# Moving the down projection of the last dense expert phase from split fp16 products to plain fp32 products

A Trainium2 kernel in raw Bass, reviewed for correctness before it was run.

## The reference

~~~python
import numpy as np
import jax
import jax.numpy as jnp
def _softmax(x, axis=-1):
    return jax.nn.softmax(x, axis=axis)
def _gelu(x):
    return jax.nn.gelu(x, approximate=True)
def _silu(x):
    return jax.nn.silu(x)
def _sigmoid(x):
    return jax.nn.sigmoid(x)
def _layernorm(x, axis=-1, eps=1e-05):
    m = jnp.mean(x, axis=axis, keepdims=True)
    v = jnp.var(x, axis=axis, keepdims=True)
    return (x - m) / jnp.sqrt(v + eps)
def _scatter_add(tgt, idx, src, axis=0):
    return tgt.at[idx].add(src)
def _segment_sum(src, seg, n):
    return jax.ops.segment_sum(src, seg, n)
kernel_name = 'mk_macaron_d1_jaxref_r8_ac37a9'
def setup_inputs(seed: int=0):
    np.random.seed(seed)
    _w = jnp.asarray
    def _L0_attn_setup():
        import jax, jax.numpy as jnp
        import numpy as np
        D_MODEL = 128
        NUM_HEADS = 16
        D_K = D_MODEL // NUM_HEADS
        BATCH, SEQ = (2, 256)
        key = jax.random.key(seed)
        k = jax.random.split(key, 5)
        std = np.sqrt(2.0 / (D_MODEL + D_MODEL)).astype(np.float32)
        return {'x': jax.random.normal(k[0], (BATCH, SEQ, D_MODEL), dtype=jnp.float32), 'WQ': jax.random.normal(k[1], (D_MODEL, D_MODEL), dtype=jnp.float32) * std, 'WK': jax.random.normal(k[2], (D_MODEL, D_MODEL), dtype=jnp.float32) * std, 'WV': jax.random.normal(k[3], (D_MODEL, D_MODEL), dtype=jnp.float32) * std, 'WO': jax.random.normal(k[4], (D_MODEL, D_MODEL), dtype=jnp.float32) * std}
    _L0_attn_in = _L0_attn_setup()
    def _L0_ffn_setup():
        import jax, jax.numpy as jnp
        import numpy as np
        B, T, D, H, E, TOPK = (2, 256, 128, 256, 8, 2)
        key = jax.random.key(seed)
        ks = jax.random.split(key, 5)
        s_in = 1.0 / np.sqrt(D)
        s_hid = 1.0 / np.sqrt(H)
        return {'x': jax.random.normal(ks[0], (B, T, D), dtype=jnp.float32), 'gate_w': jax.random.normal(ks[1], (E, D), dtype=jnp.float32) * s_in, 'w1': jax.random.normal(ks[2], (E, H, D), dtype=jnp.float32) * s_in, 'w2': jax.random.normal(ks[3], (E, D, H), dtype=jnp.float32) * s_hid, 'w3': jax.random.normal(ks[4], (E, H, D), dtype=jnp.float32) * s_in}
    _L0_ffn_in = _L0_ffn_setup()
    _d = {'L0_attn_x': _L0_attn_in['x'], 'L0_attn_WQ': _L0_attn_in['WQ'], 'L0_attn_WK': _L0_attn_in['WK'], 'L0_attn_WV': _L0_attn_in['WV'], 'L0_attn_WO': _L0_attn_in['WO'], 'L0_ffn_gate_w': _L0_ffn_in['gate_w'], 'L0_ffn_w1': _L0_ffn_in['w1'], 'L0_ffn_w2': _L0_ffn_in['w2'], 'L0_ffn_w3': _L0_ffn_in['w3']}
    _x0 = _d['L0_attn_x']
    _d['L0_attn_x'] = jax.random.normal(jax.random.fold_in(jax.random.key(seed), 1), (16, 256, 128), dtype=_x0.dtype)
    del _x0
    return _d
def reference(L0_attn_x, L0_attn_WQ, L0_attn_WK, L0_attn_WV, L0_attn_WO, L0_ffn_gate_w, L0_ffn_w1, L0_ffn_w2, L0_ffn_w3):
    def _L0_attn_ref(x, WQ, WK, WV, WO):
        import jax, jax.numpy as jnp
        import numpy as np
        D_MODEL = 128
        NUM_HEADS = 16
        D_K = D_MODEL // NUM_HEADS
        BATCH, SEQ = (2, 256)
        B, S, E = x.shape
        mask = jnp.where(jnp.triu(jnp.ones((S, S), dtype=bool), k=1), -jnp.inf, 0.0).astype(x.dtype)
        def heads(W):
            return (x @ W).reshape(B, S, NUM_HEADS, D_K).transpose(0, 2, 1, 3)
        Q, K, V = (heads(WQ), heads(WK), heads(WV))
        score = jnp.einsum('bhqd,bhkd->bhqk', Q, K) / jnp.sqrt(jnp.asarray(D_K, x.dtype))
        score = score + mask
        score = score - jnp.max(score, axis=-1, keepdims=True)
        score = jnp.exp(score)
        score = score / jnp.sum(score, axis=-1, keepdims=True)
        out = jnp.einsum('bhqk,bhkd->bhqd', score, V)
        out = out.transpose(0, 2, 1, 3).reshape(B, S, E)
        return out @ WO
    def _L0_ffn_ref(x, gate_w, w1, w2, w3):
        import jax, jax.numpy as jnp
        import numpy as np
        B, T, D, H, E, TOPK = (2, 256, 128, 256, 8, 2)
        b, t, d = x.shape
        flat = x.reshape(-1, d)
        probs = jax.nn.softmax(flat @ gate_w.T, axis=-1)
        weights, idx = jax.lax.top_k(probs, TOPK)
        weights = weights / jnp.sum(weights, axis=-1, keepdims=True)
        combine = jnp.sum(jax.nn.one_hot(idx, E, dtype=flat.dtype) * weights[..., None], axis=1)
        h1 = jnp.einsum('nd,ehd->neh', flat, w1)
        h3 = jnp.einsum('nd,ehd->neh', flat, w3)
        y = jnp.einsum('neh,edh->ned', jax.nn.silu(h1) * h3, w2)
        out = jnp.einsum('ned,ne->nd', y, combine)
        return out.reshape(b, t, d)
    x = L0_attn_x
    x = x + 0.5 * _L0_ffn_ref(_layernorm(x, axis=-1), L0_ffn_gate_w, L0_ffn_w1, L0_ffn_w2, L0_ffn_w3)
    x = x + _L0_attn_ref(_layernorm(x, axis=-1), L0_attn_WQ, L0_attn_WK, L0_attn_WV, L0_attn_WO)
    x = x + 0.5 * _L0_ffn_ref(_layernorm(x, axis=-1), L0_ffn_gate_w, L0_ffn_w1, L0_ffn_w2, L0_ffn_w3)
    return x
_drawn_inputs = setup_inputs
def setup_inputs(seed=0):
    import zlib
    import numpy as np
    out = dict(_drawn_inputs(seed))
    spreads = {}
    factors = {}
    for name, (base, spread) in spreads.items():
        noise = np.random.default_rng([zlib.crc32(name.encode()), seed]).standard_normal(out[name].shape)
        drawn = base * np.exp(spread * noise) if base else spread * noise
        out[name] = jnp.asarray(drawn.astype(out[name].dtype))
    for name, factor in factors.items():
        out[name] = (out[name] * factor).astype(out[name].dtype)
    return out
~~~

## The kernel before

This version passed the check below.

Parts that the change does not touch are left out, as marked.

~~~python
from contextlib import ExitStack
import numpy as np
import concourse.bass as bass
from concourse import mybir
F32 = mybir.dt.float32
F16 = mybir.dt.float16
BF16 = mybir.dt.bfloat16
I32 = mybir.dt.int32
ALU = mybir.AluOpType
ACT = mybir.ActivationFunctionType
AX = mybir.AxisListType
P = 128
D = 128
SEQ = 256
HEADS, DK = 16, 8
E, HID = 8, 256
TILES = 4
GTOK = TILES * P
CHUNKS = E * HID // P
LAG = 3
HG = 4
PAIRS = 8
HALF = 64
ORDER = (3, 0, 1, 2, 4, 5, 6, 7)
PARTS = 5
S_COLS = PARTS * HALF
WSCALE = 256.0
EPS = 1e-5
NEG = -1.0e30
MLIMIT = 60000.0
SM_SCALE = DK ** -0.5
SLOTS = 256
GROUPS = 8
ALL = GROUPS * TILES
R0 = (0, 16, 0, 16)
RT = (12, 16, 16, 10)
SETS, SECOND = 4, 2
D0 = (12, 26)
DT = (4, 6)
BLOCKS = tuple(n // 2 for n in DT)
NT = tuple((2 * n * P + E * (SLOTS - 1)) // SLOTS for n in RT)
NTMAX = max(NT)
RTMAX = max(RT)
ETILES = RTMAX * P // SLOTS
Y_TILE = tuple(sum(NT[:s]) for s in range(SETS))
Y_SECOND = Y_TILE[SECOND]
Y_DENSE = (0, E * BLOCKS[0])
U_TILE = tuple(y + E * BLOCKS[0] for y in Y_TILE)
U_SECOND = U_TILE[SECOND]
U_DENSE = (0, E * BLOCKS[0] + sum(NT))
U_END = U_DENSE[1] + E * BLOCKS[1]
T_DENSE = (0, BLOCKS[0])
A_TILE = tuple(sum(RT[:s]) for s in range(SETS))
D_H = 2
D_HID = 4
D_Y = 2
D_IO = 4
D_YG = 4
D_XT = 6
D_YW = 2
D_S = 1
D_ST = 1
D_PT = 4
D_O = 1
def freed(n):
    return n + 1
def done(n, depth=0):
    return n + 1 + depth
def build_macaron(nc, x_in, w_up1, w_up3, w_down, w_small, out, batches):
    groups = batches * SEQ // GTOK
    assert groups == GROUPS and batches == 2 * GROUPS
    rows = [n * SLOTS for n in NT]
    sorted_x = [nc.dram_tensor(f"sorted_x{k}", (rows[k], 2 * D), F16, kind="Internal").ap() for k in range(SETS)]
    qk_rows = [nc.dram_tensor(f"qk_rows{k}", (P, 4, GTOK), F16, kind="Internal").ap() for k in range(2)]
    sorted_y = [nc.dram_tensor(f"sorted_y{k}", (rows[k], D), F32, kind="Internal").ap() for k in range(SETS)]
    ctx = ExitStack()
    with ctx:
        def sb(name, shape, dt):
            return ctx.enter_context(nc.sbuf_tensor(name, shape, dt))
        def sem(name):
            return ctx.enter_context(nc.semaphore(name))
        X = sb("X", [P, groups * TILES * D], F32)
# ... lines 83 to 88 left out
        NSMALL = 4 * D + E
# ... lines 90 to 156 left out
        ol = sb("ol", [P, SEQ], F16)
        wstage = zc[:, :, :, :, :].rearrange("p a b c d -> p (a b c d)").bitcast(F32)[:, 0:12 * 512]\
            .rearrange("p (k n) -> p k n", n=512)
        taken = [0]
        def part_of(n, shape, dt=F16):
            size = n * int(np.prod(shape)) // (1 if dt is F32 else 2)
            cols = pt_flat[:, taken[0]:taken[0] + size]
            taken[0] += size
            assert taken[0] <= D_PT * 3 * 512
            if dt is not F32:
                cols = cols.bitcast(dt)
            if len(shape) == 1:
                return cols.rearrange("p (n a) -> p n a", n=n)
            return cols.rearrange("p (n a b) -> p n a b", n=n, a=shape[0])
        silu = part_of(D_H, [2 * SLOTS], F32)
        prod = part_of(D_H, [2 * SLOTS], F32)
        hidh = part_of(D_HID, [2 * SLOTS])
        hidl = part_of(D_HID, [2 * SLOTS])
        xd = part_of(2, [2, SLOTS])
        yw = ot[:, :, :, :].rearrange("p a b c -> p (a b c)")[:, 0:D_YW * 2 * D].rearrange("p (n a) -> p n a", n=D_YW)
        xt_first = part_of(D_XT, [2, SLOTS])
        xt_second = qksplit[:, :, :, :].rearrange("p a b c -> p (a b c)")[:, 0:D_XT * 2 * SLOTS]\
            .rearrange("p (n a b) -> p n a b", n=D_XT, a=2)
        bank = ctx.enter_context(nc.psum_tensor("bank", [P, 8, 512], F32))
        B_H1, B_H3, B_T = 0, 2, 5
        B_Y = 4, 7
        B_S, B_ST, B_O = 0, 2, 5
        B_M0, B_M1 = 6, 7
        t_bank = bank[:, B_T, 0:SLOTS].bitcast(F16)
        def y_half(n):
            return bank[:, B_Y[(n - (U_SECOND if n >= U_SECOND else 0)) % 2], 0:2 * D]
        def rt_bank(g):
            return bank[:, B_H1 + g % 2, :]
        def rg_bank(g):
            return bank[:, B_H3 + g % 2, 0:TILES * E]
        x_loaded = [sem(f"x_loaded{g}") for g in range(GROUPS)]
        small_loaded = sem("small_loaded")
        w_loaded = [sem(f"w_loaded{k}") for k in range(12)]
        w_hi = sem("w_hi")
        w_lo = sem("w_lo")
# ... lines 197 to 245 left out
        s_reduced = sem("s_reduced")
        m_combined = sem("m_combined")
        clamp_done = sem("clamp_done")
        m_placed = sem("m_placed")
        st_ready = sem("st_ready")
        exp_done = sem("exp_done")
        pv_done = sem("pv_done")
        o_copied = sem("o_copied")
        m1_ready = sem("m1_ready")
        m1_freed = sem("m1_freed")
        oh_done = sem("oh_done")
        ol_done = sem("ol_done")
        rden_done = sem("rden_done")
        on_done = sem("on_done")
        x_attn = sem("x_attn")
        qk_stored = sem("qk_stored")
        zc_done = [sem("zc_done0"), sem("zc_done1")]
        vaug_set = sem("vaug_set")
        zc_set = sem("zc_set")
        out_done = sem("out_done")
        held = sem("held")
        def hold(eng, what, value):
            eng.wait_ge(what, value)
            eng.sem_inc(held, 1)
        def no_use(eng, use, count):
            if count is m1_freed:
                eng.wait_ge(m1_freed, use)
                eng.wait_ge(m1_ready, use + 1)
            eng.sem_inc(count, 1)
        CONSTS = 22
        block = ctx.enter_context(nc.Block())
        M0_ATT = 2
        FIRST = 10
        ROUTED = FIRST
        assert batches == FIRST + 6
        def m0_route(g):
            return M0_ATT + (6 * g + 15 if g < 4 else (40, 43, 45, 48)[g - 4])
# ... lines 283 to 306 left out
        EARLY = 2 * TILES + 1
        ADD_STEPS = RT[1] // 2
        GATHERS = ([(0, t, k) for t in range(RT[0]) for k in range(2)],
# ... lines 310 to 321 left out
        AHEAD = 4
# ... lines 323 to 338 left out
        def _(sp):
            xv = x_in.rearrange("(t p) d -> p t d", p=P)
            Xv = X[:, :].rearrange("p (t d) -> p t d", d=D)
            for g in range(groups):
                sp.dma_start(Xv[:, g * TILES:(g + 1) * TILES, :], xv[:, g * TILES:(g + 1) * TILES, :])\
                    .then_inc(x_loaded[g], 16)
                if g == 0:
                    sp.dma_start(wsmall_f[:, :], w_small).then_inc(small_loaded, 16)
            def fill(k):
                sp.dma_start(sorted_x[k].rearrange("(t p) d -> p t d", p=P),
                             zeros[:, :].unsqueeze(1).broadcast_to([P, rows[k] // P, 2 * D])).then_inc(zeroed[k], 16)
            sp.wait_ge(consts, 1)
            fill(0)
            for m in range(4):
# ... lines 353 to 360 left out
            def blank_keys():
                sp.wait_ge(w_lo, 13)
                for par in range(2):
                    for side, what in ((0, zeros), (1, ones_h)):
                        sp.dma_start(zc[:, par, side].rearrange("p a b -> p (a b)").rearrange("p (n c) -> p n c", c=2 * D),
                                     what[:, :].unsqueeze(1).broadcast_to([P, 16, 2 * D])).then_inc(zc_set, 16)
            sp.wait_ge(consts, 18)
            blank_values()
            blank_keys()
            def load(s, i):
                x, loaded, _ = x_place(s, i)
                if tile_before(s, i) is not None:
                    sp.wait_ge(h3_ready, done(tile_before(s, i)))
                sp.dma_start_transpose(x, sorted_x[s][i * SLOTS:(i + 1) * SLOTS, :]).then_inc(loaded, 16)
            def store(s, i):
                y, _ = y_place(s, i)
                sp.wait_ge(y_copied, done(Y_TILE[s] + i, D_Y))
                sp.dma_start(sorted_y[s][i * SLOTS:(i + 1) * SLOTS, :].rearrange("(u p) d -> p u d", p=P), yb[:, y])\
                    .then_inc(y_stored[y], 16)
            def keep_products(g, par):
                hold(sp, m0_freed, m0_use(g, 2) + 1)
                for half in range(2):
                    if not isinstance(g, int) or g > 1:
                        hold(sp, zc_done[half], 48 * (g - 1))
                sp.dma_start(qk_rows[par], qksplit[:, par]).then_inc(qk_stored, 16)
            def stack_row(par, half, r, side):
                src = qk_rows[par].rearrange("(h i) c t -> i c h t", i=2 * DK)
                pairs = slice(4 * half, 4 * half + 4)
                part = ((1, 2), (1, 3), (0, 2))[r][side]
                sp.dma_start(zc[r:P:8, par, side, pairs, :], src[:, part, pairs, :]).then_inc(zc_done[half], 16)
            def stack(g, par, half):
                hold(sp, qk_stored, 16 * (g + 1))
# ... lines 393 to 413 left out
            def experts(tiles, beside=None, first_loads=lambda s, i: -D_XT):
                for k in range(-D_XT, len(tiles)):
                    for j, (s, i) in enumerate(tiles):
                        if max(j - D_XT, first_loads(s, i)) == k:
                            if i == 0:
                                sp.wait_ge(scattered[s], 16 * 2 * RT[s])
                            load(s, i)
                    if k >= LAG:
                        store(*tiles[k - LAG])
                    if beside:
                        beside(k)
                for tile in tiles[-LAG:]:
                    store(*tile)
            def first_groups(k):
                if k == 21:
                    keep_products(0, 0)
                if k == 24:
                    sp.wait_ge(consts, CONSTS)
                    sp.wait_ge(zc_set, 64)
                    hold(sp, qk_stored, 16)
                if 24 <= k < 36:
                    n = k - 24
                    stack_row(0, n // 6, n // 2 % 3, n % 2)
            def second_set(s, i):
                return Y_TILE[s] - 2 + i // 3 if s > 0 else -D_XT
            experts([(s, i) for s in range(SECOND) for i in range(NT[s])], first_groups, second_set)
            keep_products(1, 1)
            place_max(0, 0)
            for half in range(2):
                stack(1, 1, half)
            for b in range(batches):
                step(b, b % 4, b // 2)
                if b in (2, 4):
                    fill(1 + b // 2)
            experts([(s, i) for s in (2, 3) for i in range(NT[s])])
            ov = out.rearrange("(t p) d -> p t d", p=P)
            def finished(t, n):
                sp.dma_start(ov[:, t:t + n, :], Xv[:, t:t + n, :]).then_inc(out_done, 16)
            def dense_finished(m):
                sp.wait_ge(y_added, done(Y_DENSE[1] + E * m + E - 1, D_Y))
                finished(D0[1] + 2 * m, 2)
            def routed_finished(s, t, n):
                sp.wait_ge(x_sum, 2 * (A_TILE[s] + t + n))
                finished(R0[s] + t, n)
            for t in range(0, 12, TILES):
                routed_finished(2, t, TILES)
            dense_finished(0)
            routed_finished(2, 12, TILES)
            routed_finished(3, 0, TILES)
            dense_finished(1)
            routed_finished(3, 4, TILES)
            routed_finished(3, 8, 2)
            dense_finished(2)
            sp.wait_ge(out_done, 16 * 10)
        @block.gpsimd
        def _(pool):
# ... lines 470 to 479 left out
            def routing_constants():
                ps.iota(rank[:, :, :], pattern=[[0, ALL], [-1, E]], base=E, channel_multiplier=0,
                        allow_small_or_imprecise_dtypes=True).then_inc(consts, 1)
                ps.memset(ones_b[:, :], 1.0).then_inc(consts, 1)
                ps.memset(earlier[:, :], 1.0).then_inc(consts, 1)
                ps.memset(chosen[:, RTMAX, :], 0.0).then_inc(consts, 1)
                ps.memset(before[:, :, :], 1.0).then_inc(consts, 1)
                ps.iota(bounds[:, :, :], pattern=[[0, E], [SLOTS, ETILES]], base=0, channel_multiplier=0,
                        allow_small_or_imprecise_dtypes=True).then_inc(consts, 1)
                ps.iota(tile_no[:, :, :], pattern=[[1, NTMAX], [0, E - 1]], base=0, channel_multiplier=0,
                        allow_small_or_imprecise_dtypes=True).then_inc(consts, 1)
                pool.wait_ge(consts, 13)
                ps.affine_select(out=earlier[:, :], in_=earlier[:, :], compare_op=ALU.is_ge, fill=0.0,
# ... lines 493 to 529 left out
            FREE = 12
            def batch_pace(b, u):
                pool.wait_ge(st_ready, done(PAIRS * b + u))
            def first_pace(n):
                if n >= FREE:
                    pool.wait_ge(hi_done, done((n - FREE) * 7 // 10, D_H))
                elif n >= 4 and n % 2 == 0:
                    pool.wait_ge(rg_ready, min(GROUPS, 3 + n // 2))
            def scatter(s, t, pace=None, ks=range(2)):
                if t == 0 and 0 in ks:
# ... lines 540 to 571 left out
            for d, (s, t, k) in enumerate(GATHERS[0]):
                pool.wait_ge(y_ready, done(gather_unit(0, d), D_HID))
                gather(s, t, [k])
                if d == 12:
                    layer_norm(1)
            def clamp(b, q):
                part = negmax[:, q % 2].rearrange("p h a s -> p s (h a)")
                hold(pool, m_combined, 3 * (b + 1))
                ps.tensor_scalar(negmax_h[:, q % 2], part[:, 0:PARTS + 1:PARTS, :],
                                 -MLIMIT, MLIMIT, ALU.max, ALU.min).then_inc(clamp_done, 1)
            def step(b, q, G, scores=True, ln=True, gathers=(), route=None, scatters=(None, ())):
                first, moments = scatters
                for slot in range(PAIRS):
# ... lines 585 to 608 left out
            for d in range(2 * RT[3]):
                pool.wait_ge(hi_done, done(U_TILE[2] + LAG + 6 * d // 10, D_H))
                scatter(3, d // 2, ks=[d % 2])
            for d, (s, t, k) in enumerate(GATHERS[1]):
                pool.wait_ge(y_ready, done(gather_unit(1, d), D_HID))
                gather(s, t, [k])
        @block.scalar
        def _(act):
# ... lines 617 to 624 left out
            act.wait_ge(small_loaded, 16)
            s_.activation(wsh[:, :], wsmall_f[:, 0:4 * D], ACT.Copy, scale=WSCALE).then_inc(w_hi, 1)
            def x_high(use, par):
                act.wait_ge(m0_ready, done(use))
# ... lines 629 to 665 left out
            def hidden(n):
                act.wait_ge(h1_ready, done(n))
                act.wait_ge(prod_done, freed(n))
                s_.activation(silu[:, n % D_H], bank[:, B_H1 + n % 2, :], ACT.Silu, scale=1.0 / WSCALE)\
                    .then_inc(silu_done, 1)
            def hidden_high(n):
                act.wait_ge(prod_done, done(n, D_H))
                act.wait_ge(y_ready, freed(n))
                s_.activation(hidh[:, n % D_HID], prod[:, n % D_H], ACT.Copy).then_inc(hi_done, 1)
            def y_copy(s, i):
                y, uses = y_place(s, i)
                n = U_TILE[s] + i
                act.wait_ge(y_ready, done(n, D_HID))
                act.wait_ge(y_stored[y], 16 + 16 * uses)
                s_.activation(yb[:, y].rearrange("p a b -> p (a b)"), y_half(n), ACT.Copy)\
                    .then_inc(y_copied, 1)
            def ahead(n, begin, end):
                if n < end:
                    hidden(n)
                if begin < n <= end:
                    hidden_high(n - 1)
            def y_weigh(p, i):
                m, e = dense_unit(p, i)
                n, k = U_DENSE[p] + i, Y_DENSE[p] + i
                act.wait_ge(y_ready, done(n, D_HID))
                if k >= D_YW:
                    act.wait_ge(y_added, done(k - D_YW, D_Y))
                for u in range(2):
                    s_.activation(yw[:, k % D_YW, u * D:(u + 1) * D], y_half(n)[:, u * D:(u + 1) * D],
                                  ACT.Copy, scale=comb[:, 2 * m + u, e:e + 1]).then_inc(y_weighted, 1)
            def experts(s, end, beside=None):
                for i in range(NT[s]):
                    y_copy(s, i)
                    ahead(U_TILE[s] + i + LAG, 0, end)
                    if i + LAG == NT[s] - 1 and s == 3:
                        block_copy(1, 0)
                    if beside:
                        beside(i + LAG)
            def dense(p, end, beside=None):
                act.wait_ge(comb_done, p + 1)
                for i in range(E * BLOCKS[p]):
                    m, e = dense_unit(p, i)
                    y_weigh(p, i)
                    ahead(U_DENSE[p] + i + LAG, 0, end)
                    if p == 1 and e == 1 and m < BLOCKS[p] - 1:
                        block_copy(p, m + 1)
                    if beside:
                        beside(i)
            def weight_high(k):
                for n, w in enumerate((w1h, w3h, w2h)):
                    act.wait_ge(w_loaded[3 * k + n], 16)
                    s_.activation(w[:, k * 512:(k + 1) * 512], wstage[:, 3 * k + n, :], ACT.Copy,
                                  scale=WSCALE).then_inc(w_hi, 1)
            for g in range(GROUPS):
                normalise_first(g)
# ... lines 721 to 749 left out
            def v_copy(G, par):
                act.wait_ge(m0_ready, done(m0_use(G, 3)))
                s_.activation(vaug[:, par, :, :, 0:DK],
                             bank[:, B_M0, :].rearrange("p (t h d) -> p t h d", t=TILES, d=DK),
                             ACT.Copy, scale=1.0 / WSCALE).then_inc(m0_freed, 1)
            def o_copy(b, q, half):
                act.wait_ge(pv_done, done(4 * b + 2 * half + 1, D_PT))
# ... lines 757 to 763 left out
            def o_high(use):
                act.wait_ge(m1_ready, done(use))
                s_.activation(oh[:, :], bank[:, B_M1, 0:SEQ], ACT.Copy).then_inc(oh_done, 1)
            def step(b, q, G, prev=True, route=None):
                for u in range(PAIRS):
                    hg = u // 2
                    if u % 2 == 0:
                        act.wait_ge(pv_done, freed(4 * b + hg))
                    act.wait_ge(st_ready, done(PAIRS * b + u))
                    s_.activation(pt[:, hg, (u % 2) * 768:(u % 2 + 1) * 768].rearrange("p (a n) -> p a n", a=2),
                                  bank[:, B_ST:B_ST + 2, 0:384], ACT.Exp, scale=SM_SCALE).then_inc(exp_done, 1)
                    if u == 0 and prev:
                        o_copy(b - 1, q - 1, 1)
# ... lines 777 to 836 left out
        def _(dve):
# ... lines 838 to 852 left out
            def normalise(n, t, tile):
                if t == 0:
                    dve.wait_ge(rstd_done, done(n))
                v_.tensor_scalar(xn[:, t, :], x_tile(tile), meanvar[:, t, 0:1], rstd[:, t:t + 1],
                                 ALU.subtract, ALU.mult).then_inc(xn_done, 1)
            def x_low(n_hi, use, par):
                dve.wait_ge(m0_hi, done(n_hi))
# ... lines 860 to 891 left out
            def statistics(s, g, buf):
                row_stats(ORDER[g] if s else g, buf)
                row_means(s, g, buf)
            def bc(col, n):
                return col.unsqueeze(2).broadcast_to([P, n, E])
            links = [0]
            def link(ins):
                ins.then_inc(gate_step, 1)
                links[0] += 1
# ... lines 901 to 921 left out
            def places(s):
# ... lines 923 to 931 left out
                v_.scalar_tensor_tensor(place[:, 0:n, :],
                                        start[:, :].unsqueeze(1).broadcast_to([P, n, E]), float(SLOTS),
                                        bank[:, B_M0, 0:n * E].rearrange("p (a b) -> p a b", b=E),
                                        ALU.mult, ALU.add).then_inc(m0_freed, 1)
            def rows_of_tokens(s):
                n = RT[s]
                dve.wait_ge(m0_freed, M0_SUMS[s] + 1)
                for k, hot in enumerate((hot1, hot2)):
                    link(v_.tensor_tensor(score[:, 0:n, :], hot[:, R0[s]:R0[s] + n, :], place[:, 0:n, :], ALU.mult))
                    link(v_.tensor_reduce(rowf[:, k, 0:n], score[:, 0:n, :], AX.X, ALU.add))
                v_.tensor_scalar(row[:, s, :, 0:n], rowf[:, :, 0:n], 1.0, None, ALU.mult).then_inc(rows_done, 1)
            def tile_experts(s):
                n = NT[s]
                link(v_.tensor_tensor(passed[:, 0:n, :], tile_no[:, 0:n, :],
                                      start[:, 1:E].unsqueeze(1).broadcast_to([P, n, E - 1]),
                                      ALU.is_ge))
                link(v_.tensor_reduce(expert[:, 0:n], passed[:, 0:n, :], AX.X, ALU.add))
                v_.tensor_scalar(woffset[:, s, 0:n], expert[:, 0:n], float(HID), None, ALU.mult)\
                    .then_inc(tiles_done, 1)
            def weights(use, p, t0, n):
                ts = slice(t0, t0 + n)
                dve.wait_ge(gate_tanh, use + 1)
                link(v_.tensor_scalar(weight[:, p, 0, ts], top[:, 5, ts], 1.0, 0.25 / WSCALE,
                                      ALU.add, ALU.mult))
                link(v_.tensor_scalar(weight[:, p, 1, ts], top[:, 5, ts], -1.0, -0.25 / WSCALE,
                                      ALU.add, ALU.mult))
            def combine(p):
                n = DT[p]
                ts, cs = slice(D0[p], D0[p] + n), slice(0, n)
                link(v_.tensor_tensor(comb[:, cs, :], hot1[:, ts, :], bc(weight[:, p, 0, ts], n), ALU.mult))
                link(v_.tensor_tensor(score[:, ts, :], hot2[:, ts, :], bc(weight[:, p, 1, ts], n), ALU.mult))
                v_.tensor_tensor(comb[:, cs, :], comb[:, cs, :], score[:, ts, :], ALU.add)\
                    .then_inc(comb_done, 1)
            def low_part(n):
                q = n % D_HID
                dve.wait_ge(hi_done, done(n, D_H))
                dve.wait_ge(y_ready, freed(n))
                v_.tensor_tensor(hidl[:, q], prod[:, n % D_H], hidh[:, q], ALU.subtract)\
                    .then_inc(lo_done, 1)
            def product(n):
                dve.wait_ge(h3_ready, done(n))
                dve.wait_ge(silu_done, done(n, D_H))
                dve.wait_ge(hi_done, freed(n))
                dve.wait_ge(lo_done, freed(n))
                v_.scalar_tensor_tensor(prod[:, n % D_H], bank[:, B_H3 + n % 2, :], 1.0 / WSCALE,
                                        silu[:, n % D_H], ALU.mult, ALU.mult).then_inc(prod_done, 1)
            def add(s, t):
                a = A_TILE[s] + t
                buf, tile = a % D_YG, R0[s] + t
                dve.wait_ge(gathered[buf], 32 * (a // D_YG + 1))
                for k in range(2):
                    v_.scalar_tensor_tensor(x_tile(tile), yg[:, buf, k, :],
                                            weight[:, s // SECOND, k, tile:tile + 1],
                                            x_tile(tile), ALU.mult, ALU.add).then_inc(x_sum, 1)
                    dve.wait_ge(x_sum, 2 * a + k + 1)
            def weighted_add(p, i):
                m, e = dense_unit(p, i)
                k = Y_DENSE[p] + i
                dve.wait_ge(y_weighted, 2 * (k + 1))
                if e > 0:
                    dve.wait_ge(y_added, done(k - (BLOCKS[0] if p == 0 else 1), D_Y))
                tiles = x_tile(D0[p] + 2 * m, 2)
                v_.tensor_tensor(tiles, yw[:, k % D_YW, :], tiles, ALU.add).then_inc(y_added, 1)
            def units(n0, n1, beside=None):
                for n in range(n0, n1):
                    product(n)
                    low_part(n - 1)
                    if beside:
                        beside(n - LAG)
            def dense(p, beside):
                for i in range(E * BLOCKS[p]):
                    n = U_DENSE[p] + i
                    if n + LAG < U_END:
                        product(n + LAG)
                    if n + LAG - 1 < U_END:
                        low_part(n + LAG - 1)
                    weighted_add(p, i)
                    beside(n)
            def weight_low(k):
                cols = slice(k * 512, (k + 1) * 512)
                for n, (hi, lo) in enumerate(((w1h, w1l), (w3h, w3l), (w2h, w2l))):
                    dve.wait_ge(w_hi, 2 + 3 * k + n)
                    v_.scalar_tensor_tensor(lo[:, cols], wstage[:, 3 * k + n, :], WSCALE, hi[:, cols],
                                            ALU.mult, ALU.subtract).then_inc(w_lo, 1)
            def statistics_first(g):
                dve.wait_ge(x_loaded[g], 16)
                statistics(0, g, g)
            for g in range(4):
                statistics_first(g)
            for g in range(GROUPS):
                if g >= 2:
                    logits_first(g - 2)
                if g == 5:
# ... lines 1025 to 1069 left out
            def q_low(G, par):
                dve.wait_ge(m0_hi, done(3 * G + 1))
                v_.scalar_tensor_tensor(qksplit[:, par, 0, :], bank[:, B_M0, :], 1.0 / WSCALE,
                                        qksplit[:, par, 1, :], ALU.mult, ALU.subtract).then_inc(m0_freed, 1)
            def k_low(G, par):
                dve.wait_ge(m0_hi, done(3 * G + 2))
                v_.scalar_tensor_tensor(qksplit[:, par, 3, :], bank[:, B_M0, :], 1.0 / WSCALE,
                                        qksplit[:, par, 2, :], ALU.mult, ALU.subtract).then_inc(m0_freed, 1)
            def row_max(b, q, k, b0=B_S):
                dve.wait_ge(s_ready, done(PAIRS * b + k))
                v_.tensor_reduce(negmax[:, q % 2, k, :, 0:PARTS],
                                 bank[:, b0:b0 + 2, 0:S_COLS].rearrange("p a (s k) -> p a s k", k=HALF),
                                 AX.X, ALU.max, negate=True).then_inc(s_reduced, 1)
            def combine_max(b, q):
                dve.wait_ge(s_reduced, done(PAIRS * b + PAIRS - 1, D_S))
                lower, upper = slice(0, HALF), slice(HALF, P)
                part = negmax[:, q % 2].rearrange("p h a s -> p (h a) s")
                v_.tensor_reduce(part[lower, :, PARTS], part[lower, :, 1:PARTS], AX.X, ALU.min).then_inc(m_combined, 1)
                v_.tensor_reduce(part[upper, :, PARTS], part[upper, :, 2:PARTS], AX.X, ALU.min).then_inc(m_combined, 1)
                v_.tensor_tensor(part[upper, :, 0], part[upper, :, 0], part[upper, :, 1], ALU.min).then_inc(m_combined, 1)
            def o_norm(b, u0, qb):
                use = u0 + qb
# ... lines 1092 to 1101 left out
            def x_add(b, u0, tail=False):
                dve.wait_ge(m1_ready, done(u0 + (3 if tail else 4)))
                v_.scalar_tensor_tensor(x_tile(tile_of(b - 1), 2), bank[:, B_M1, 0:2 * D], 1.0 / WSCALE,
                                        x_tile(tile_of(b - 1), 2), ALU.mult, ALU.add).then_inc(m1_freed, 1)
            def step(b, q, G, prev=True, adds=(), route=None, buf=None):
                odd = q % 2 == 1
                for k in range(PAIRS):
# ... lines 1109 to 1251 left out
        def _(pe):
# ... lines 1253 to 1318 left out
            COLUMNS, PIECE = 40, 4
# ... lines 1320 to 1347 left out
            def tile_up(s, i, between=None):
# ... lines 1349 to 1351 left out
                for ready, read, b0, wh, wl in ((h1_ready, silu_done, B_H1, w1h, w1l),
                                                (h3_ready, prod_done, B_H3, w3h, w3l)):
                    pe.wait_ge(read, freed(n))
                    for c in range(2):
                        cols = bass.ds(columns[s][i] + c * P, P)
                        last = split_product(bank[:, b0 + n % 2, c * SLOTS:(c + 1) * SLOTS],
                                             wh[:, cols], wl[:, cols], x[:, 0], x[:, 1])
                    last.then_inc(ready, 1)
                    if between is not None and ready is h1_ready:
                        between()
            def down(n, offset):
                q = n % D_HID
                toks = [[slice(c * SLOTS + u * P, c * SLOTS + (u + 1) * P) for c in range(2)] for u in range(2)]
                dst = [y_half(n)[:, u * D:(u + 1) * D] for u in range(2)]
                pe.wait_ge(hi_done, done(n, D_H))
                for u in range(2):
                    for c in range(2):
                        cols = bass.ds(offset + c * D, D)
                        t_.matmul(dst[u], hidh[:, q, toks[u][c]], w2h[:, cols], start=u + c == 0, stop=False,
                                  skip_group_check=True)
                        t_.matmul(dst[u], hidh[:, q, toks[u][c]], w2l[:, cols], start=False, stop=False,
                                  skip_group_check=True)
                pe.wait_ge(lo_done, done(n, D_H))
                for u in range(2):
                    for c in range(2):
                        cols = bass.ds(offset + c * D, D)
                        last = t_.matmul(dst[u], hidl[:, q, toks[u][c]], w2h[:, cols], start=False, stop=c == 1,
                                         skip_group_check=True)
                last.then_inc(y_ready, 1)
            def tile_down(s, i):
                if s == SECOND and i == 1:
                    pe.wait_ge(m1_freed, M1_TAIL + 4)
                if s == 0 and i < 2:
                    pe.wait_ge(y_weighted, 2 * (Y_DENSE[1] - 1 + i))
                pe.wait_ge(y_copied, freed(Y_TILE[s] + i))
                down(U_TILE[s] + i, columns[s][i])
            def dense_down(p, n):
                e = dense_unit(p, n)[1]
                if n >= 2:
                    pe.wait_ge(y_weighted, 2 * (Y_DENSE[p] + n - 1))
                elif p == 1:
                    pe.wait_ge(y_copied, done(sum(NT) - 2 + n, D_Y))
                down(U_DENSE[p] + n, e * HID)
            def experts(s, beside=None):
                for i in range(NT[s]):
                    tile_down(s, i)
                    later = i + LAG - NT[s]
                    if later < 0:
                        tile_up(s, i + LAG, (lambda: block_parts(1, 0)) if s == 3 and later == -1 else None)
                    elif s in (0, 2):
                        tile_up(s + 1, later)
                    elif s == 3:
                        dense_up(1, later)
                    if beside:
                        beside(i + LAG)
            def dense(p, beside=None):
                count = E * BLOCKS[p]
                for i in range(count):
                    m, e = dense_unit(p, i)
                    dense_down(p, i)
                    if i + LAG < count:
                        turn = p == 1 and e == 0 and m + 1 < BLOCKS[p]
                        dense_up(p, i + LAG, (lambda: block_parts(p, m + 1)) if turn else None)
                    elif p == 0:
                        tile_up(0, i + LAG - count)
                    if beside:
                        beside(i)
# ... lines 1419 to 1441 left out
            WQ, WK, WV, WO = (slice(k * D, (k + 1) * D) for k in range(4))
# ... lines 1443 to 1458 left out
            def score_products(b, q, u, G_z=None, b0=B_S, spare=0):
# ... lines 1460 to 1462 left out
                if not spare or PAIRS * b + u > spare:
                    pe.wait_ge(s_reduced, freed(PAIRS * b + u) - spare)
                for n in range(2):
                    for a in range(2):
# ... lines 1467 to 1486 left out
            def score_t_products(b, q, u):
                par, e = (q // 2) % 2, q % 2
                if u == 0:
                    pe.wait_ge(m_placed, 32 * (b + 1))
                pe.wait_ge(exp_done, freed(PAIRS * b + u))
                for kb in range(2):
                    k0 = e * SEQ + kb * P
# ... lines 1494 to 1499 left out
            def score_t_masks():
                for a in range(2):
                    t_.matmul(causal_ends(bank[side(0), B_ST + a, 0:384])[:, :, 0:HALF], one(a),
                              causal_t[side(a), :, HALF * (a + 1):HALF * a + P], start=False, stop=True, skip_group_check=True)
                    last = t_.matmul(causal_ends(bank[side(1), B_ST + a, 0:384]), one(a), causal_t[side(a), :, HALF * a:HALF * a + P],
                                     start=False, stop=True, skip_group_check=True)
                last.then_inc(st_ready, 1)
            def max_transpose(b, q, use):
                pe.wait_ge(clamp_done, done(b))
# ... lines 1509 to 1545 left out
            def o_project(use):
# ... lines 1547 to 1550 left out
                last.then_inc(m1_ready, 1)
            def step(b, q, G, prev=True, route=None):
                par = (q // 2 + 1) % 2
                for u in range(PAIRS):
# ... lines 1555 to 1623 left out
            o_back(batches, 0, M1_TAIL, 1)
            pe.wait_ge(exp_done, done(PAIRS * batches - 1, D_ST))
            tile_up(2, 0)
            o_transpose(M1_TAIL + 2)
# ... lines 1628 to 1642 left out
_INS = ("x_in", "w_up1", "w_up3", "w_down", "w_small")
def kernel(L0_attn_x, L0_attn_WQ, L0_attn_WK, L0_attn_WV, L0_attn_WO, L0_ffn_gate_w, L0_ffn_w1,
# ... lines 1645 to 1657 left out
    args = [nc.dram_tensor(n, arrays[n].shape, F32, kind="ExternalInput").ap() for n in _INS]
    out = nc.dram_tensor("out", (batches * SEQ, D), F32, kind="ExternalOutput").ap()
# ... lines 1660 to 1663 left out
~~~

## The change

In the closing dense phase (`p == 1`) each down projection used hi/lo fp16 halves of the hidden values, which cost a ScalarE pass, a VectorE pass and three matmuls per piece. The change keeps the hidden values in fp32 in `hidf`, reloads `w_down` in fp32 into the staging area that attention has finished with, and does one plain matmul per piece. The high and low passes are dropped for units from `U_DENSE[1]` on. Because the reloaded weights are not multiplied by `WSCALE`, `combine(1)` multiplies it back into the combine weights.

~~~diff
--- before.py
+++ after.py
@@ -52,8 +52,9 @@
 T_DENSE = (0, BLOCKS[0])
 A_TILE = tuple(sum(RT[:s]) for s in range(SETS))
 D_H = 2
 D_HID = 4
+D_HIDF = 3
 D_Y = 2
 D_IO = 4
 D_YG = 4
 D_XT = 6
@@ -174,8 +175,10 @@
         hidl = part_of(D_HID, [2 * SLOTS])
         xd = part_of(2, [2, SLOTS])
         yw = ot[:, :, :, :].rearrange("p a b c -> p (a b c)")[:, 0:D_YW * 2 * D].rearrange("p (n a) -> p n a", n=D_YW)
         xt_first = part_of(D_XT, [2, SLOTS])
+        hidf = xt_first[:, :, :, :].rearrange("p n a b -> p (n a b)").bitcast(F32)\
+            .rearrange("p (n a) -> p n a", n=D_HIDF)
         xt_second = qksplit[:, :, :, :].rearrange("p a b c -> p (a b c)")[:, 0:D_XT * 2 * SLOTS]\
             .rearrange("p (n a b) -> p n a b", n=D_XT, a=2)
         bank = ctx.enter_context(nc.psum_tensor("bank", [P, 8, 512], F32))
         B_H1, B_H3, B_T = 0, 2, 5
@@ -260,8 +263,9 @@
         x_attn = sem("x_attn")
         qk_stored = sem("qk_stored")
         zc_done = [sem("zc_done0"), sem("zc_done1")]
         vaug_set = sem("vaug_set")
+        w2f_loaded = sem("w2f_loaded")
         zc_set = sem("zc_set")
         out_done = sem("out_done")
         held = sem("held")
         def hold(eng, what, value):
@@ -444,8 +448,11 @@
             for b in range(batches):
                 step(b, b % 4, b // 2)
                 if b in (2, 4):
                     fill(1 + b // 2)
+            sp.wait_ge(st_ready, done(PAIRS * batches - 1))
+            for m in range(4):
+                sp.dma_start(wstage[:, m, :], w_down[:, m * 512:(m + 1) * 512]).then_inc(w2f_loaded, 16)
             experts([(s, i) for s in (2, 3) for i in range(NT[s])])
             ov = out.rearrange("(t p) d -> p t d", p=P)
             def finished(t, n):
                 sp.dma_start(ov[:, t:t + n, :], Xv[:, t:t + n, :]).then_inc(out_done, 16)
@@ -681,9 +688,9 @@
                     .then_inc(y_copied, 1)
             def ahead(n, begin, end):
                 if n < end:
                     hidden(n)
-                if begin < n <= end:
+                if begin < n <= min(end, U_DENSE[1]):
                     hidden_high(n - 1)
             def y_weigh(p, i):
                 m, e = dense_unit(p, i)
                 n, k = U_DENSE[p] + i, Y_DENSE[p] + i
@@ -957,10 +964,13 @@
                                       ALU.add, ALU.mult))
             def combine(p):
                 n = DT[p]
                 ts, cs = slice(D0[p], D0[p] + n), slice(0, n)
-                link(v_.tensor_tensor(comb[:, cs, :], hot1[:, ts, :], bc(weight[:, p, 0, ts], n), ALU.mult))
-                link(v_.tensor_tensor(score[:, ts, :], hot2[:, ts, :], bc(weight[:, p, 1, ts], n), ALU.mult))
+                scale = WSCALE if p == 1 else 1.0
+                link(v_.scalar_tensor_tensor(comb[:, cs, :], hot1[:, ts, :], scale, bc(weight[:, p, 0, ts], n),
+                                             ALU.mult, ALU.mult))
+                link(v_.scalar_tensor_tensor(score[:, ts, :], hot2[:, ts, :], scale, bc(weight[:, p, 1, ts], n),
+                                             ALU.mult, ALU.mult))
                 v_.tensor_tensor(comb[:, cs, :], comb[:, cs, :], score[:, ts, :], ALU.add)\
                     .then_inc(comb_done, 1)
             def low_part(n):
                 q = n % D_HID
@@ -970,8 +980,14 @@
                     .then_inc(lo_done, 1)
             def product(n):
                 dve.wait_ge(h3_ready, done(n))
                 dve.wait_ge(silu_done, done(n, D_H))
+                if n >= U_DENSE[1]:
+                    if n - D_HIDF >= U_DENSE[1]:
+                        dve.wait_ge(y_ready, done(n - D_HIDF, D_HID))
+                    v_.scalar_tensor_tensor(hidf[:, (n - U_DENSE[1]) % D_HIDF], bank[:, B_H3 + n % 2, :], 1.0 / WSCALE,
+                                            silu[:, n % D_H], ALU.mult, ALU.mult).then_inc(prod_done, 1)
+                    return
                 dve.wait_ge(hi_done, freed(n))
                 dve.wait_ge(lo_done, freed(n))
                 v_.scalar_tensor_tensor(prod[:, n % D_H], bank[:, B_H3 + n % 2, :], 1.0 / WSCALE,
                                         silu[:, n % D_H], ALU.mult, ALU.mult).then_inc(prod_done, 1)
@@ -1002,9 +1018,9 @@
                 for i in range(E * BLOCKS[p]):
                     n = U_DENSE[p] + i
                     if n + LAG < U_END:
                         product(n + LAG)
-                    if n + LAG - 1 < U_END:
+                    if n + LAG - 1 < U_DENSE[1]:
                         low_part(n + LAG - 1)
                     weighted_add(p, i)
                     beside(n)
             def weight_low(k):
@@ -1377,8 +1393,18 @@
                         cols = bass.ds(offset + c * D, D)
                         last = t_.matmul(dst[u], hidl[:, q, toks[u][c]], w2h[:, cols], start=False, stop=c == 1,
                                          skip_group_check=True)
                 last.then_inc(y_ready, 1)
+            def plain_down(n, e):
+                pe.wait_ge(prod_done, done(n, D_H))
+                hid = hidf[:, (n - U_DENSE[1]) % D_HIDF]
+                for u in range(2):
+                    for c in range(2):
+                        col = (2 * e + c) * D
+                        last = t_.matmul(y_half(n)[:, u * D:(u + 1) * D], hid[:, c * SLOTS + u * P:c * SLOTS + (u + 1) * P],
+                                         wstage[:, col // 512, col % 512:col % 512 + D], start=u + c == 0, stop=c == 1,
+                                         skip_group_check=True)
+                last.then_inc(y_ready, 1)
             def tile_down(s, i):
                 if s == SECOND and i == 1:
                     pe.wait_ge(m1_freed, M1_TAIL + 4)
                 if s == 0 and i < 2:
@@ -1390,9 +1416,13 @@
                 if n >= 2:
                     pe.wait_ge(y_weighted, 2 * (Y_DENSE[p] + n - 1))
                 elif p == 1:
                     pe.wait_ge(y_copied, done(sum(NT) - 2 + n, D_Y))
-                down(U_DENSE[p] + n, e * HID)
+                if p == 1:
+                    pe.wait_ge(w2f_loaded, 64)
+                    plain_down(U_DENSE[1] + n, e)
+                else:
+                    down(U_DENSE[0] + n, e * HID)
             def experts(s, beside=None):
                 for i in range(NT[s]):
                     tile_down(s, i)
                     later = i + LAG - NT[s]
~~~

## The check

The check is the build for the chip, then a run in the instruction-level simulator with its race detector on. The run must end, and the outputs must be finite and agree with the reference within bounds. The ways it can end:

A. it passes
B. a data race: two accesses to the same memory (SBUF, PSUM or DRAM) that nothing orders, a PSUM bank conflict among them
C. a semaphore race: a wait that different increments can meet, or an increment or clear that is not ordered with a wait and can change what the wait sees
D. deadlock or hang: instructions wait on each other for ever, whether the build finds the cycle, the simulator stops, or the run times out
E. NaN or inf turns up in an output or on the way
F. wrong values: finite, but they differ from the reference by more than the check allows
G. a read of memory that was never written or still holds another tile's data, or an access out of bounds
H. the build refuses the kernel: no space, an operand or instruction that the hardware rules do not allow, or a check of the builder such as low-precision accumulation
I. the chip stops the program with an error

## The review, before the run

**Constants.** `NT` = (19, 23, 23, 17), so `sum(NT)` = 82. `U_TILE` = (16, 35, 58, 81), `U_DENSE` = (0, 98), `U_END` = 122. Plain units are n = 98..121.

**Semaphores of the removed passes (riskiest).** With `done(n, D_H)` = n + 3, `hi_done` and `lo_done` start at 2 and gain one per unit.

- ScalarE now stops at `if begin < n <= min(end, U_DENSE[1])`. The last call is `hidden_high(97)`, so `hi_done` ends at 2 + 98 = 100.
- Every `low_part(n)` still begins with `dve.wait_ge(hi_done, done(n, D_H))`, so `low_part(98)` needs 101.
- In VectorE's `dense`, the guard became `n + LAG - 1 < U_DENSE[1]`. That drops calls from n + 2 = 100 upward. In phase 1 the loop starts at n = 98, so it never made the calls for 98 and 99.
- The old kernel had to call `low_part(98)` and `low_part(99)` before `dense(1)`, because `down(98)` waited for `lo_done` 101 and passed. `units` fits: `product(n)` followed by an unguarded `low_part(n - 1)`. Since `dense(1)` opens with `product(101)`, the stretch before it must reach n = 100 and so call `low_part(98)` and `low_part(99)`.
- The diff touches neither `units`, nor the waits in `low_part`, nor the caller in the omitted part. Those two calls remain.

Trace: at n = 98, `product(98)` writes `hidf` slot 0 and `low_part(97)` finds `hi_done` = 100. At n = 99, `product(99)` runs, then `low_part(98)` waits for 101. ScalarE will never supply it.

VectorE stops there. `prod_done` stays at 102, so `plain_down(100)`, which waits for `done(100, 2)` = 103, cannot start. `hidden(102)` also needs 103. `weighted_add` never runs, and SP's output waits cannot all be met.

**`wstage` over `zc`.** Four chunks of 512 fp32 are 8 KiB, which is `zc[:, 0, 0]`. SP waits for `st_ready` 128, the last score product of batch 15. Batches 14 and 15 use parity 1, and PE waited on the stacking and max DMAs before its reads. No race seen. PE does not need SP's loads before that point, so this wait adds no cycle.

**`w2f_loaded`.** Four DMAs of 16 make 64, and PE waits for 64. Safe.

**`hidf` over `xt_first`.** 6·2·256 fp16 equals 3·512 fp32, an exact fit. It lies in the last quarter of `pt`, whose PV reads precede `h3_ready` of unit 98 on PE. Second-half loads should use `xt_second`; `x_place` is not shown. Reuse waits on `y_ready` for n − 3. Safe.

**`prod_done`.** Still one increment per unit, so the waits that free `silu` and the H3 banks keep their meaning.

**PSUM.** `start` is set only at u = c = 0. By the Trainium skill's page "PSUM — Partial Sum Buffer", that clears the written bits of the whole bank, so the second column range overwrites on its first matmul and then adds. Bank reuse is still guarded by `y_weighted` and `y_copied`.

**Indices and operands.** `col` = (2e + c)·128 never crosses a 512 boundary, and `hid` slices are 128 columns. Both operands are fp32. The `scalar_tensor_tensor` shapes in `combine` match.

**Numerics.** `weight` carries 0.25/`WSCALE`. Phase 1 restores `WSCALE` in both addends, matching unscaled `w_down`. Fp32 products are no less accurate than the split.

**Other `hi_done` readers.** The GpSimd scatter pacing peaks at unit 58 + 3 + 11 = 72, below 98. Safe.

**Least trusted place:** `low_part(n - 1)` in `units`, at the hand-over from routed set 3 to `dense(1)`. ScalarE's cut is by unit number, while VectorE's cut is only inside `dense`.

Chances: A 4%, B 3%, C 1%, D 88%, E 1%, F 1%, G 1%, H 1%, I 0%.

Forecast: D.

## The result

The version deadlocked.

~~~text
DeadlockException: Deadlock detected!
simulate(): machine quiescent with 18 timeline(s) still parked — deadlock:
  core 0 I-16991: parked on DeviceAcquire { device: Engine { engine: PE, component: WAIT_STAGE }, role: OTHER, parts: DeviceParts { mask: 65535, mode: 0 } }
  core 0 I-16991: parked on SemWait { wait: SyncWait { sync_type: semaphore, id: 142, ant_name: Some("prod_done"), wait_mode: sem_ge_imm, wait_value: Some(103), wait_reg: None }, receive_overhead_ns: 29 }
  core 0 I-16992: parked on DeviceAcquire { device: Engine { engine: PE, component: WAIT_STAGE }, role: OTHER, parts: DeviceParts { mask: 65535, mode: 0 } }
  core 0 I-16993: parked on DeviceAcquire { device: Engine { engine: PE, component: WAIT_STAGE }, role: OTHER, parts: DeviceParts { mask: 65535, mode: 0 } }
  core 0 I-16994: parked on DeviceAcquire { device: Engine { engine: PE, component: WAIT_STAGE }, role: OTHER, parts: DeviceParts { mask: 65535, mode: 0 } }
  core 0 I-16995: parked on DeviceAcquire { device: Engine { engine: PE, component: WAIT_STAGE }, role: OTHER, parts: DeviceParts { mask: 65535, mode: 0 } }
  core 0 I-16996: parked on DeviceAcquire { device: Engine { engine: PE, component: WAIT_STAGE }, role: OTHER, parts: DeviceParts { mask: 65535, mode: 0 } }
  core 0 I-16999: parked on DeviceAcquire { device: Engine { engine: PE, component: WAIT_STAGE }, role: OTHER, parts: DeviceParts { mask: 65535, mode: 0 } }
  core 0 I-1763: parked on SemWait { wait: SyncWait { sync_type: semaphore, id: 193, ant_name: Some("x_sum"), wait_mode: sem_ge_imm, wait_value: Some(72), wait_reg: None }, receive_overhead_ns: 8 }
  core 0 I-3542: parked on SemWait { wait: SyncWait { sync_type: semaphore, id: 142, ant_name: Some("prod_done"), wait_mode: sem_ge_imm, wait_value: Some(103), wait_reg: None }, receive_overhead_ns: 8 }
  core 0 I-3544: parked on DeviceAcquire { device: Engine { engine: Activation, component: WAIT_STAGE }, role: OTHER, parts: DeviceParts { mask: 65535, mode: 0 } }
  core 0 I-6131: parked on SemWait { wait: SyncWait { sync_type: semaphore, id: 143, ant_name: Some("hi_done"), wait_mode: sem_ge_imm, wait_value: Some(101), wait_reg: None }, receive_overhead_ns: 11 }
  core 0 I-677: parked on SemWait { wait: SyncWait { sync_type: semaphore, id: 193, ant_name: Some("x_sum"), wait_mode: sem_ge_imm, wait_value: Some(72), wait_reg: None }, receive_overhead_ns: 0 }
[cut]
~~~

## The repair

A later version passed the same check. Against the failing version:

~~~diff
--- before.py
+++ after.py
@@ -1005,19 +1005,20 @@
                 k = Y_DENSE[p] + i
                 dve.wait_ge(y_weighted, 2 * (k + 1))
                 if e > 0:
                     dve.wait_ge(y_added, done(k - (BLOCKS[0] if p == 0 else 1), D_Y))
                 tiles = x_tile(D0[p] + 2 * m, 2)
                 v_.tensor_tensor(tiles, yw[:, k % D_YW, :], tiles, ALU.add).then_inc(y_added, 1)
             def units(n0, n1, beside=None):
                 for n in range(n0, n1):
                     product(n)
-                    low_part(n - 1)
+                    if n - 1 < U_DENSE[1]:
+                        low_part(n - 1)
                     if beside:
                         beside(n - LAG)
             def dense(p, beside):
                 for i in range(E * BLOCKS[p]):
                     n = U_DENSE[p] + i
                     if n + LAG < U_END:
                         product(n + LAG)
                     if n + LAG - 1 < U_DENSE[1]:
                         low_part(n + LAG - 1)
~~~

## Why

**The lines.** The change ends the fp16 high pass by unit number. In ScalarE's `ahead`, `if begin < n <= min(end, U_DENSE[1])` makes `hidden_high(97)` the last call, because `U_DENSE[1]` is 16 + 82 = 98. On VectorE only `dense` received a matching limit, `if n + LAG - 1 < U_DENSE[1]`. The other caller printed, `units`, still runs `low_part(n - 1)` without a condition, and `low_part` still opens with `dve.wait_ge(hi_done, done(n, D_H))`.

**Where the two meet.** In phase 1, `dense` starts with `product(101)` at n = 98, since `LAG` is 3. Units 98, 99 and 100 are therefore handled before it. The call to `units` is in lines left out, but the tool shows that it got as far as the trip for unit 99. I-6131 is parked on `hi_done` at 101, and `done(98, 2)` = 101. Among the printed waits only `low_part(98)` asks for that value: `product` returns before its `hi_done` wait from unit 98 on, and the GpSimd pacing stays far lower. In `dense`, no call for 98 can be made.

**Order of events on VectorE.**
- Trip n = 98 of `units`: `product(98)`, then `low_part(97)`, which needs 100 and passes.
- Trip n = 99: `product(99)` brings `prod_done` to 102, then `low_part(98)` waits for 101.
- The increment to 101 would come from `hidden_high(98)`, which ScalarE's program no longer contains. This is a missing producer rather than a cycle.

**What stops behind it.** `product(100)` stands after the parked wait, so `prod_done` stays at 102.
- I-3542 waits for 103, which is `freed(102)` in `hidden(102)`.
- PE's I-16991 also waits for 103. In code order the first candidate is `dense_up(1, 4)`, unit 102, if it guards its H3 bank as `tile_up` does. Next comes `plain_down(100)`, with `done(100, 2)` = 103. The body of `dense_up` is not printed, so the choice stays open.
- Two instructions wait for `x_sum` at 72. That equals SP's `routed_finished(2, 4, 4)`, 2 · (28 + 4 + 4). `x_sum` is raised by VectorE's `add`, so it stops too. The engine of each of the two is not printed.

**The repair.** `if n - 1 < U_DENSE[1]:` before `low_part(n - 1)` in `units` is the whole of it. `low_part(97)` remains and `down(97)` still needs it; the calls for 98 and 99 go. No unrelated lines are changed.

It is a cure. `plain_down` reads `hidf` and never `hidl`, so nothing consumes the dropped results. Supplying the missing `hi_done` counts instead would have kept a pass without use: `low_part(98)` reads `prod`, which the new branch of `product` does not write, and no printed line reads its result. The later version passed the same check, which also covers the new buffers, the weight reload and the scaling.

**Not settled.** The tool's list is cut, so 18 timelines are reported and fewer are named. The lines that preset `hi_done` are not printed; a preset of 2 fits every value above.

## On a chip

It would hang there too, since no instruction ever raises `hi_done` to 101 and VectorE's queue is strict FIFO. The Trainium skill's page "Debugging Trainium Hangs" names an unsatisfiable set of semaphore waits as a cause of kernel hangs. This rests on the skill pages, which also state the FIFO order, and on the code; no chip run is shown.

## The review in hindsight

The review was right, in letter and in cause. The deciding step was to compare the two cut-offs: ScalarE's by unit number, VectorE's only inside `dense`. It then asked who must have called `low_part(98)` in the old kernel, where `down(98)` waited for `lo_done`. That gave the call through `units` although the call site is left out. Its values 101 for `hi_done` and 103 for `prod_done` are the ones the tool printed.

One detail is loose. It names `plain_down(100)` as the PE instruction that cannot start. That is true, but `dense_up(1, 4)` for unit 102 comes earlier in PE's order and reuses the H3 bank that `product(100)` must read. PE may therefore have parked there first. "`weighted_add` never runs" holds only for phase 1. Neither point affects the forecast.

## What to carry to other kernels

When a change removes a pass for some units, list every call site of the producer and of each consumer, and give the last unit that each still handles. In a software pipeline the first units of a phase are often run by the previous phase's loop, so a limit placed only in the new phase's loop can miss the hand-over. For each semaphore whose increments were cut, compute its final value and compare it with the largest wait that remains.
